# A change to a kernel

A Trainium2 kernel in raw Bass. Each change is traced through the code before it is run; then its result is given, and at the end why.

## The inputs

From the reference program:

~~~python
kernel_name = 'mk_flamingo_gated_d1_seqx_r4_59b707'
~~~

The reference program's inputs, by name, type and shape:

~~~text
x: float32 [4, 512, 256]
ctx_1024: float32 [4, 512, 256]
g_xattn: float32 [1]
g_ffn: float32 [1]
L0_xattn_wq: float32 [256, 256]
L0_xattn_bq: float32 [256]
L0_xattn_wk: float32 [256, 256]
L0_xattn_bk: float32 [256]
L0_xattn_wv: float32 [256, 256]
L0_xattn_bv: float32 [256]
L0_ffn_Wq: float32 [256, 256]
L0_ffn_Wk_c: float32 [256, 64]
L0_ffn_Wv_c: float32 [256, 64]
L0_ffn_Wk: float32 [64, 256]
L0_ffn_Wv: float32 [64, 256]
L0_ffn_Wo: float32 [256, 256]
L0_ffn_W_shared_in: float32 [256, 1024]
L0_ffn_W_shared_out: float32 [512, 256]
L0_ffn_W1_shared: float32 [256, 1024]
L0_ffn_W2_experts: float32 [8, 512, 256]
L0_ffn_Wg_gate: float32 [256, 2]
L0_ffn_We_gate: float32 [256, 8]
L0_ffn_group_bias: float32 [2]
L0_ffn_expert_bias: float32 [8]
L0_ffn_norm1_w: float32 [256]
L0_ffn_norm2_w: float32 [256]
~~~

## The kernel

This version passes the check below. Parts that the changes do not touch are left out, as marked.

~~~python
from contextlib import ExitStack
import numpy as np
import concourse.bass as bass
from concourse import mybir
F32 = mybir.dt.float32
BF16 = mybir.dt.bfloat16
I32 = mybir.dt.int32
U32 = mybir.dt.uint32
ALU = mybir.AluOpType
ACT = mybir.ActivationFunctionType
AX = mybir.AxisListType
P = 128
# ... lines 13 to 27 left out
def flamingo_block(nc, x, ctx_in, g_xattn, g_ffn, wq, bq, wk, bk, wv, bv,
                   f_wq, f_wkc, f_wvc, f_wk, f_wv, f_wo, f_in, f_out, f_w1, f_w2,
                   f_gg, f_ge, f_gb, f_eb, n1, n2, rope, out):
    B, L, D = x.shape
    NH = 16
    DH = D // NH
    TT = L // P
# ... lines 35 to 42 left out
    NT = B * TT
    NPAIR = EPG * (EPG - 1) // 2
    NCLS = NGRP * NPAIR
    NSTAGE = 4
    META = D + 8
# ... lines 48 to 153 left out
    LAST += [("base", 0), ("borders",)] + [("base", t_) for t_ in range(1, NT)]
    for name_, *at_ in LAST:
# ... lines 156 to 171 left out
        else:
            take_end("base", at_, "V")
# ... lines 174 to 178 left out
    def end_emptied(name, t):
        k = EAT[name, t]
        who = ETILES[k][2]
        return who, sum(w == who for _, _, w in ETILES[:k + 1])
    es = ExitStack()
    with es:
# ... lines 185 to 208 left out
        before_ = sb("before", [P, P], F32)
# ... lines 210 to 232 left out
        srows = mix[:, 0:NT * META].rearrange("p (t c) -> p t c", t=NT)
# ... lines 234 to 248 left out
        scale_ = sb("scale", [P, 2 * NN, TT], F32)
        shift_ = sb("shift", [P, 2 * NN, TT], F32)
        mhalf = sb("mhalf", [P, TT], F32)
# ... lines 252 to 272 left out
        tmp = sb("tmp", [P, 4 * NT * NCLS], F32)
# ... lines 274 to 285 left out
        ssq = sb("ssq", [P, NT], F32)
        rs = sb("rs", [P, NT], F32)
# ... lines 288 to 339 left out
        s_ev = sem("end_tile_emptied_by_dve")
# ... lines 341 to 355 left out
        s_ss = sem("squares_summed")
        s_rs = sem("result_scale_ready")
# ... lines 358 to 377 left out
        def gate_done(k):
            name, b, p = GATES[k]
            return end_emptied(f"{name}{b}", 2 * p + 1)[1]
        def gate_half(k):
            name, b, p = GATES[k]
            return end_emptied(f"{name}{b}", 2 * p)[1]
# ... lines 384 to 389 left out
        def _(sp):
# ... lines 391 to 428 left out
            def stack(n):
# ... lines 430 to 432 left out
                def put(X, part, ready):
                    sp.wait_ge(ready[X], n + 1)
# ... lines 435 to 453 left out
                ready = (s_p0, s_p1, s_spl)
                if n == 0:
                    for part in range(NPART):
                        put(1, part, ready[part])
                    put(0, 0, ready[0])
                    sp.wait_ge(s_scr[1], SCR[1])
                    keys(0)
                    put(0, 1, ready[1])
                    put(0, 2, ready[2])
# ... lines 463 to 472 left out
                if n == 1:
                    for X in (1, 0):
                        for part in range(NPART):
                            put(X, part, ready[part])
                else:
                    for part in range(NPART):
                        put(0, part, ready[part])
                        put(1, part, ready[part])
# ... lines 481 to 511 left out
            for b in range(B):
                if b:
                    sp.wait_ge(s_srt[b - 1], 16)
                sp.dma_start(srows[:, b * TT:(b + 1) * TT, :], tiles_of(scrf, b)[:, :, 0:META]).then_inc(s_srt[b], 16)
# ... lines 516 to 526 left out
        def _(pool):
            k = [0]
            def link(ins):
                k[0] += 1
                ins.then_inc(s_pool, 1)
                pool.wait_ge(s_pool, k[0])
# ... lines 533 to 535 left out
            for m in (identf, identb):
                pool.affine_select(out=m[:], in_=m[:], compare_op=ALU.not_equal, fill=1.0, base=0,
                                   pattern=[[-1, P]], channel_multiplier=1).then_inc(s_id, 1)
            link(pool.memset(mhalf[:], -0.5))
            def row_scale(b, kind):
# ... lines 541 to 546 left out
                pool.tensor_tensor(mean[:], st[:, :, 1], st[:, :, 4], ALU.add)
                link(pool.tensor_tensor(nvar[:], st[:, :, 2], st[:, :, 5], ALU.add))
                pool.tensor_tensor(mdif[:], mdif[:], mdif[:], ALU.mult)
                pool.tensor_scalar(mean[:], mean[:], -0.5, None, ALU.mult)
                link(pool.tensor_scalar(nvar[:], nvar[:], 1.0 / D, 1e-5 if layer else 1e-6, ALU.mult, ALU.add))
                link(pool.tensor_scalar(mdif[:], mdif[:], 0.25, None, ALU.mult))
                link(pool.tensor_tensor(nvar[:], nvar[:], mdif[:], ALU.add))
                if not layer:
                    link(pool.tensor_tensor(mdif[:], mean[:], mean[:], ALU.mult))
                    link(pool.tensor_tensor(nvar[:], nvar[:], mdif[:], ALU.add))
                link(pool.tensor_tensor(sc, nvar[:], mhalf[:], ALU.pow))
                if layer:
                    link(pool.tensor_tensor(shift_[:, 2 * e + b % 2], mean[:], sc, ALU.mult))
                pool.sem_inc(s_ny[kind], 1)
            def rotated_sum(m, X):
                pool.wait_ge(s_rot[X], SELF_NO[m])
                link(pool.tensor_tensor(qk[X][:], qk[X][:], rb[X], ALU.add))
# ... lines 564 to 573 left out
            def add_heads(b, g):
# ... lines 575 to 578 left out
                link(pool.tensor_scalar(heads, heads, tg[:, 0:1], None, ALU.mult))
                link(pool.tensor_tensor(xs, xs, heads, ALU.add))
                if g == NG - 1:
                    pool.sem_inc(s_x1, 1)
            def stats(m):
                kind, b = INST[m]
                row_scale(b, "x" if kind == "c" else "x1")
            def constants():
                cells = NT * NCLS
                half = cells // 2
                pool.memset(before_[:], 1.0).then_inc(s_cst, 1)
                pool.memset(ones[:], 1.0).then_inc(s_cst, 1)
                pool.memset(upto[:], 1.0).then_inc(s_cst, 1)
                pool.wait_ge(s_cst, 4)
                pool.affine_select(out=before_[:], in_=before_[:], compare_op=ALU.is_gt, fill=0.0, base=0,
                                   pattern=[[1, P]], channel_multiplier=-1).then_inc(s_cst, 1)
                for i in range(2):
                    pool.affine_select(out=upto[:, i, 0:cells], in_=upto[:, i, 0:cells], compare_op=ALU.is_gt, fill=0.0,
                                       base=-half * i, pattern=[[1, cells]], channel_multiplier=-1).then_inc(s_cst, 1)
                    pool.affine_select(out=upto[:, i, cells:], in_=upto[:, i, cells:], compare_op=ALU.is_gt, fill=0.0,
                                       base=-half * i, pattern=[[NT, NCLS]], channel_multiplier=-1).then_inc(s_cst, 1)
                pool.iota(tstart[:], pattern=[[P, NT]], base=0, channel_multiplier=0,
                          allow_small_or_imprecise_dtypes=True).then_inc(s_cst, 1)
                pool.iota(runno[:], pattern=[[1, 8]], base=1, channel_multiplier=0,
                          allow_small_or_imprecise_dtypes=True).then_inc(s_cst, 1)
                pool.iota(rows[:, :, D + 4], pattern=[[P, NT]], base=0, channel_multiplier=1,
                          allow_small_or_imprecise_dtypes=True).then_inc(s_cst, 1)
                pool.memset(rows[:, :, D + 5:META], 0.0).then_inc(s_cst, 1)
                pool.memset(tabs[:, 0:4, :], 0.0).then_inc(s_cst, 1)
                pool.wait_ge(s_cst, 14)
                for lane in range(2):
                    e = 0
                    for r, c in enumerate(STARTS[lane]):
                        end = STARTS[lane][r + 1] if r + 1 < len(STARTS[lane]) else NCLS
                        pool.memset(tabs[:, lane, c:c + 1], 1.0).then_inc(s_cst, 1)
                        pool.memset(tabs[:, 4 + lane, c:end], float(r + 1)).then_inc(s_cst, 1)
                        pool.memset(tabs[:, 2 + lane, c:c + 1], float(CLASSES[c][lane] - e)).then_inc(s_cst, 1)
                        e = CLASSES[c][lane]
            stats(0)
            for i in range(2):
                pool.memset(stacks[96:P, 1, i * NG // 2:(i + 1) * NG // 2], 1.0).then_inc(s_one, 1)
            pool.wait_ge(s_one, 2)
            stats(1)
            for X in (1, 0):
                rest(1, X)
                third_part(1, X)
            pool.wait_ge(s_tg, 1)
            pool.memset(fg[:, :, NR:RW], 0.0).then_inc(s_cst, 1)
            constants()
            for n in range(NI):
                for g in range(NG):
                    gi = n * NG + g
                    for s in range(STEPS):
                        if s == AT_HEADS and gi > 0 and group_inst(gi - 1)[0] == "c":
                            add_heads(group_inst(gi - 1)[1], (gi - 1) % NG)
                        for what, m, i in HOOKS.get((n, g, s), []):
                            if what == "stats":
                                stats(m)
                            elif what == "sum":
                                rotated_sum(m, i)
                            elif what == "rest":
                                rest(m, i)
                            elif what == "part2":
                                third_part(m, i)
                            elif what == "fastats":
                                row_scale(m, "y")
            row_scale(B - 1, "y")
            def spread(dst, tile, source, done):
                pool.indirect_dma_start(dst[:], bass.IndirectOffsetOnAxis(ap=place[:, tile:tile + 1], axis=0), source, None).then_inc(done, 16)
            pool.wait_ge(s_plc, 1)
            for t in range(NT):
                spread(scrf, t, rows[:, t, :], s_scf)
            for b in range(B):
                for j in range(b * TT // 2, (b + 1) * TT // 2):
                    pool.wait_ge(s_ea, end_emptied(f"fout{b}", j % (TT // 2))[1])
                    for t in range(2):
                        spread(scrs, 2 * j + t, held[:, j % NSTAGE, t * D:(t + 1) * D], s_scs[j % NSTAGE])
            pool.wait_ge(s_ssh, 16 * B)
            for b in range(B):
                pool.wait_ge(s_srt[b], 16)
                pool.wait_ge(s_ef, EAT[f"sorted{b}", CT - 1] + 1)
                y = srows[:, b * TT:(b + 1) * TT, 0:D]
# ... lines 661 to 667 stand in the diff
                pool.indirect_dma_start(outs, bass.IndirectOffsetOnAxis(ap=tok[:, t:t + 1], axis=0),
                                        ostage[:, t % 8, :], None).then_inc(s_st[t % 8], 16)
            for t in range(NT):
                if t == NT - 1:
                    store(t - 1)
                result_scale(t)
                if 0 < t < NT - 1:
                    store(t - 1)
            store(NT - 1)
        @block.scalar
        def _(act):
            for X, b_ in ((1, bk), (0, bq)):
                for o in range(2):
                    act.dma_start(bqk[:, X, o:o + 1], b_.rearrange("(h o d) -> o d h", h=NH, o=2)[o],
                                  allow_slow_non_contiguous=True).then_inc(s_wb, 16)
            act.dma_start(bv_bc[:], bv.unsqueeze(0).to_broadcast([P, D])).then_inc(s_bv, 16)
            act.wait_ge(s_pool, 1)
            nc.scalar.activation(tg[:], mhalf[:, 0:2], ACT.Tanh)
            def copy_values(gi):
                act.wait_ge(s_pv, TT * (gi + 1))
                if gi:
                    act.wait_ge(s_rf, turned[gi - 1])
                nc.scalar.activation(oT[:], ps[:, 6, :], ACT.Copy).then_inc(s_oc, 1)
            def max_turned(gi):
                act.wait_ge(s_mtf, gi + 1)
                ge(act, s_mrow, (gi - 1) * 16)
                nc.scalar.activation(mTs[:, gi % 2, :], slot_bank(("turned", gi))[:, 0:P // 2].bitcast(BF16)[0:MROWS, :],
                                     ACT.Copy).then_inc(s_mts, 1)
            def max_rows(gi):
                act.wait_ge(s_mts, gi + 1)
                act.dma_start(qs[STK:KROWS, gi % NG, :, :], mTs[:, gi % 2, :]).then_inc(s_mrow, 16)
            def normalise(m, half):
                kind, b = INST[m]
                norm = "x" if kind == "c" else "x1"
                e = 2 * NORMS.index(norm) + b % 2
                act.wait_ge(s_ny[norm], b + 1)
                for tt in (2 * half, 2 * half + 1):
                    last = nc.scalar.activation(src[b][:, tt, :], xin[b][:, tt, :], ACT.Identity,
                                                bias=shift_[:, e, tt:tt + 1], scale=scale_[:, e, tt:tt + 1])
                last.then_inc(s_src, 1)
            def full(key):
                act.wait_ge(s_tf, FILLED[key])
                return slot_bank(key)
            def first_part(m, X):
                if INST[m][0] == "c":
                    act.wait_ge(s_ta, EMPTIED["proj", m, 5 + 2 * X][1])
                else:
                    act.wait_ge(s_sum[X], SELF_NO[m])
                ge(act, s_scr[X], m * SCR[X])
                nc.scalar.activation(parts[X][:, 0], qk[X][:], ACT.Copy).then_inc(s_p0[X], 1)
            def second_part(m, X):
                act.wait_ge(s_r0[X], m + 1)
                nc.scalar.activation(parts[X][:, 1], qk[X][:], ACT.Copy).then_inc(s_p1[X], 1)
            def cross_tile(m, t):
                key = ("proj", m, t)
                if t < 2 * CT:
                    nc.scalar.activation((nT, cT)[t // CT][:, t % CT, :], full(key), ACT.Copy).then_inc(s_ta, 1)
                elif t < 8:
                    X, o = divmod(t - 4, 2)
                    if o == 0:
                        ge(act, s_spl[X], m)
                    nc.scalar.activation(qk[X][:, o, :], full(key), ACT.Identity, bias=bqk[:, X, o:o + 1]).then_inc(s_ta, 1)
            def self_tile(m, t):
                key = ("proj", m, t)
                if t < CT:
                    nc.scalar.activation(nT[:, t, :], full(key), ACT.Copy).then_inc(s_ta, 1)
                elif t == 4:
                    nc.scalar.activation(cT[:, 0, :], full(key), ACT.Copy).then_inc(s_ta, 1)
                elif t >= 7:
                    if t == 7:
                        act.wait_ge(s_pv, (m - 1) * KTS)
                    h = t - 7
                    v = full(key).rearrange("p (t h d) -> p t h d", t=2, h=NH)
                    nc.scalar.activation(vp[m % 2][:, 2 * h:2 * h + 2, :, 0:DH], v, ACT.Copy).then_inc(s_ta, 1)
                    if t == 8:
                        act.wait_ge(s_ta, EMPTIED[key][1])
                        act.sem_inc(s_vp, 1)
            def begin_parts(m, X):
                ge(act, s_scr[X], m * SCR[X])
                for o in range(2):
# ... lines 748 to 767 left out
                    elif t == 4:
                        second_part(1, 1)
            def turned_attention(b, t):
                nc.scalar.activation(nT[:, t, :], full(("fa", b, t)), ACT.Copy).then_inc(s_ta, 1)
            begin()
            act.wait_ge(s_ws, 16 * N_SMALL)
            nc.scalar.activation(tg[:], gates[:], ACT.Tanh).then_inc(s_tg, 1)
            begin_second()
            act.wait_ge(s_wt, 3)
            max_turned(0)
            max_rows(0)
            first_part(1, 0)
            for n in range(NI):
                for g in range(NG):
                    gi = n * NG + g
                    for s in range(STEPS):
                        u = gi * STEPS + s
                        kt = gi * TT + s // HG
                        act.wait_ge(s_sT, u + 1)
                        if s % HG == 0 and kt >= PROB_SLOTS:
                            act.wait_ge(s_pv, kt - PROB_SLOTS + 1)
                        nc.scalar.activation(prob[:, kt % PROB_SLOTS, s % HG, :], slot_bank(("unit", u)),
                                             ACT.Exp, scale=SC).then_inc(s_exp, 1)
                        if (gi, s) == (0, AT_COPY):
                            second_part(1, 0)
                        if s == AT_COPY and gi > 0:
                            copy_values(gi - 1)
                        if s == AT_MAX and gi + 1 < GROUPS:
                            max_turned(gi + 1)
                        if s == AT_ROWS and gi + 1 < GROUPS:
                            max_rows(gi + 1)
                        for what, m, i in HOOKS.get((n, g, s), []):
                            if what == "norm":
                                normalise(m, i)
                            elif what == "empty" and OWNER[INST[m][0]][i] == "A":
                                (cross_tile if INST[m][0] == "c" else self_tile)(m, i)
                            elif what == "part0":
                                first_part(m, i)
                            elif what == "part1":
                                second_part(m, i)
                            elif what == "faempty" and OWNER["fa"][i] == "A":
                                turned_attention(m, i)
            copy_values(GROUPS - 1)
            def end_full(name, t):
                act.wait_ge(s_ef, EAT[name, t] + 1)
                return end_bank(name, t)
            def end_turn(name, b):
                for c in range(CT):
                    nc.scalar.activation(xT[b][:, c, :], end_full(f"{name}{b}", c), ACT.Copy).then_inc(s_ea, 1)
            def tanh(k, name, b, p):
                if k >= 4:
                    act.wait_ge(s_ev, gate_half(k - 4))
                nc.scalar.activation(th[k % 4], end_full(f"{name}{b}", 2 * p), ACT.Tanh, scale=0.5).then_inc(s_th, 1)
            def held_shared(b):
                for h in range(TT // 2):
                    j = b * TT // 2 + h
                    if j >= NSTAGE:
                        act.wait_ge(s_scs[j % NSTAGE], 32 * (j // NSTAGE))
                    nc.scalar.activation(held[:, j % NSTAGE, :], end_full(f"fout{b}", h), ACT.Copy).then_inc(s_ea, 1)
            for name, *at in LAST:
                if name in ("turn", "sorted"):
                    end_turn(name, *at)
                elif name in ("nets", "routed"):
                    for p in range(HT):
                        if at[1] <= 2 * p < at[2]:
                            tanh((B * (name == "routed") + at[0]) * HT + p, name, at[0], p)
                    if (name, at[0]) == ("nets", 1) and at[2] == NETT:
                        act.wait_ge(s_zr, 1)
                        nc.scalar.activation(ez[:], zr[:], ACT.Exp).then_inc(s_ez, 1)
                elif name == "router":
                    nc.scalar.activation(oT[:], end_full("router", 0), ACT.Copy).then_inc(s_ea, 1)
                elif name == "fa":
                    for c in range(CT):
                        nc.scalar.activation(nT[:, c, :], end_full("fa", c), ACT.Copy).then_inc(s_ea, 1)
                elif name == "fout":
                    held_shared(*at)
            act.wait_ge(s_run, 1)
            act.wait_ge(s_ev, gate_done(2 * B * HT - 1))
            for j, c in enumerate(COPIES):
                if j >= 4:
# ... lines 848 to 853 stand in the diff
            def mark(ins):
                k[0] += 1
                ins.then_inc(s_dve, 1)
            def settle():
                dve.wait_ge(s_dve, k[0])
            def link(ins):
                mark(ins)
                settle()
            def ready(s):
                settle()
                dve.sem_inc(s, 1)
            V = nc.vector
            V.memset(m2[:], 0.0).then_inc(s_ini, 1)
            V.memset(ps[:, 6, :], 0.0).then_inc(s_ini, 1)
            V.memset(oh[:, NT * NCLS:], 0.0).then_inc(s_ini, 1)
            V.memset(vp[0][:, :, :, DH:VM], 1.0).then_inc(s_ini, 1)
            V.memset(vp[1][:, :, :, DH:VM], 1.0).then_inc(s_ini, 1)
            for e in range(EPG):
                V.memset(rank0[:, :, :, e:e + 1], float(e)).then_inc(s_ini, 1)
            def weight(j, n):
                dve.wait_ge(s_wt, n)
                w_ = ps[:, 2 + j, :].rearrange("p (c n) -> p c n", c=CT)
                if j == 2:
                    V.tensor_copy(wT[:, j], w_).then_inc(s_wtd, 1)
                    return
                for c in range(CT):
                    V.tensor_copy(wT[:, j, c].rearrange("p (d h) -> p d h", h=NH),
                                  w_[:, c].rearrange("p (h d) -> p d h", h=NH)).then_inc(s_wtd, 1)
            def setup():
                dve.wait_ge(s_ws, 16 * N_SMALL)
                dve.wait_ge(s_tg, 1)
                V.tensor_scalar(n2_bc[:], n2_bc[:], tg[:, 1:2], None, ALU.mult).then_inc(s_ini, 1)
                for w_, raw in [(fq[:, c_, :], hT[:, 0, c_ * D:(c_ + 1) * D]) for c_ in range(CT)] + [(fkv[0:DC, :], hT[0:DC, 1, 0:D])]:
                    for f in range(2):
                        V.tensor_copy(w_[:, f * P:(f + 1) * P].rearrange("p (j h) -> p j h", h=NH),
                                      raw.rearrange("p (h j f) -> p f j h", f=2, j=DH // 2)[:, f]).then_inc(s_ini, 1)
                dve.wait_ge(s_ini, 5 + EPG + 1 + 6)
                dve.sem_inc(s_set, 1)
            def statistics(b, kind, t):
                ge(dve, s_ny[kind], b)
                for tt in range(TT):
                    mark(V.bn_stats(bst[:, NORMS.index(kind), tt, :], t[:, tt, :]))
                ready(s_bst[kind])
            def scaled(b, kind, dst, t, w):
                e = 2 * NORMS.index(kind) + b % 2
                dve.wait_ge(s_ny[kind], b + 1)
                for tt in range(TT):
                    mark(V.scalar_tensor_tensor(out=dst[:, tt, :], in0=t[:, tt, :], scalar=scale_[:, e, tt:tt + 1], in1=w[:],
                                                op0=ALU.mult, op1=ALU.mult))
                settle()
            def stats(m):
                kind, b = INST[m]
                if kind == "c":
                    dve.wait_ge(s_ldx[b], 16)
                else:
                    dve.wait_ge(s_x1, b + 1)
                statistics(b, "x" if kind == "c" else "x1", xin[b])
            def rest_of(m, X):
                dve.wait_ge(s_p0[X], m + 1)
                link(V.tensor_tensor(qk[X][:], qk[X][:], parts[X][:, 0], ALU.subtract))
                dve.sem_inc(s_r0[X], 1)
            def later_parts(X):
                link(V.tensor_copy(parts[X][:, 1], qk[X][:]))
                dve.sem_inc(s_p1[X], 1)
                link(V.tensor_tensor(parts[X][:, 2], qk[X][:], parts[X][:, 1], ALU.subtract))
                dve.sem_inc(s_spl[X], 1)
            def full(key):
                dve.wait_ge(s_tf, FILLED[key])
                return slot_bank(key)
            def cross_values(m, h):
                if h == 0:
                    ge(dve, s_pv, (m - 1) * KTS)
                v = full(("proj", m, 8 + h)).rearrange("p (t h d) -> p t h d", t=2, h=NH)
                for t in range(2):
                    ins = V.tensor_tensor(vp[m % 2][:, 2 * h + t, :, 0:DH], v[:, t],
                                          bv_bc[:].rearrange("p (h d) -> p h d", h=NH), ALU.add)
                    if t:
                        ins.then_inc(s_tv, 1)
                    else:
                        mark(ins)
                if h:
                    dve.wait_ge(s_tv, EMPTIED["proj", m, 9][1])
                    ready(s_vp)
            def rotate(m, X, half):
                t = 2 + 3 * X + half
                if half == 0:
                    ge(dve, s_spl[X], m)
                    e = full(("proj", m, t))
                    mark(V.tensor_tensor(qk[X][:, 0, :], e, rope_sb[:, 0, :], ALU.mult))
                    V.tensor_tensor(qk[X][:, 1, :], e, rope_sb[:, 1, :], ALU.mult).then_inc(s_tv, 1)
                else:
                    o = full(("proj", m, t))
                    mark(V.scalar_tensor_tensor(out=rb[X][:, 0, :], in0=o, scalar=-1.0, in1=rope_sb[:, 1, :],
                                                op0=ALU.mult, op1=ALU.mult))
                    V.tensor_tensor(rb[X][:, 1, :], o, rope_sb[:, 0, :], ALU.mult).then_inc(s_tv, 1)
                    dve.wait_ge(s_tv, EMPTIED["proj", m, t][1])
                    ready(s_rot[X])
            def sum_of(m, X):
                dve.wait_ge(s_rot[X], SELF_NO[m])
                link(V.tensor_tensor(qk[X][:], qk[X][:], rb[X], ALU.add))
# ... lines 954 to 966 left out
            def begin_rest(m, X):
                ge(dve, s_spl[X], m)
                for o in range(2):
                    dve.wait_ge(s_p0[X] if o else s_hp[X], m + 1)
                    V.scalar_tensor_tensor(out=qk[X][:, o, :], in0=full(("proj", m, 4 + 2 * X + o)), scalar=bqk[:, X, o:o + 1],
                                           in1=parts[X][:, 0, o, :], op0=ALU.add, op1=ALU.subtract).then_inc(s_tv, 1)
# ... lines 973 to 981 left out
            def add_tile(y, h, tile):
                yy = y[:, 2 * h:2 * h + 2, :]
                return V.tensor_tensor(yy, yy, tile.rearrange("p (t n) -> p t n", t=2), ALU.add)
# ... lines 985 to 993 left out
            def row_max(q):
# ... lines 995 to 1000 left out
                if p + 1 == PAIRS // NG:
# ... lines 1002 to 1007 left out
                    mark(V.tensor_tensor(o[:, 1], m, o[:, 0], ALU.subtract))
                    ready(s_m2)
            def heads_out(gi):
# ... lines 1011 to 1018 left out
                V.tensor_tensor(sa[b % 2][:, :, g * HG * DH:(g + 1) * HG * DH].rearrange("p t (h d) -> p t h d", h=HG),
                                o[:, :, :, 0:DH], rec[:].unsqueeze(3).to_broadcast([P, TT, HG, DH]), ALU.mult).then_inc(s_re, 1)
# ... lines 1021 to 1070 left out
            def end_settle(name, t):
                dve.wait_ge(s_ev, end_emptied(name, t)[1])
# ... lines 1073 to 1075 left out
            def route_logits():
                logits = end_full("logits", 0).rearrange("p (t b n) -> p b t n", t=TT, b=B)[:, :, :, 0:NR]
                V.tensor_tensor(lg[:].rearrange("p (b t) n -> p b t n", b=B), logits,
                                gb_bc[:].unsqueeze(1).unsqueeze(1).to_broadcast([P, B, TT, NR]), ALU.add).then_inc(s_ev, 1)
            def route_shift():
                end_settle("logits", 0)
                mark(V.tensor_tensor(gmx[:], lg[:, :, 0:1], lg[:, :, 1:2], ALU.max))
                link(V.tensor_reduce(emx[:], el, AX.X, ALU.max))
                mark(V.tensor_tensor(zr[:, :, 0:NGRP], lg[:, :, 0:NGRP], gmx[:].to_broadcast([P, NT, NGRP]), ALU.subtract))
                mark(V.tensor_tensor(zr[:, :, NGRP:NR].rearrange("p t (g e) -> p t g e", g=NGRP), el,
                                     emx[:].unsqueeze(3).to_broadcast([P, NT, NGRP, EPG]), ALU.subtract))
                ready(s_zr)
            def route_group():
                dve.wait_ge(s_ez, 1)
                mark(V.tensor_reduce(esum[:], ee, AX.X, ALU.add))
                mark(V.tensor_tensor(gsum[:], ez[:, :, 0:1], ez[:, :, 1:2], ALU.add))
                mark(V.tensor_tensor(gtop[:], ez[:, :, 0:1], ez[:, :, 1:2], ALU.max))
                mark(V.tensor_tensor(gm[:, :, 1:2], ez[:, :, 1:2], ez[:, :, 0:1], ALU.is_gt))
                link(V.tensor_copy(rank[:], rank0[:].to_broadcast([P, NT, NGRP, EPG])))
                mark(V.reciprocal(esum[:], esum[:]))
                mark(V.reciprocal(gsum[:], gsum[:]))
                link(V.tensor_scalar(gm[:, :, 0:1], gm[:, :, 1:2], -1.0, 1.0, ALU.mult, ALU.add))
                mark(V.tensor_tensor(gtop[:], gtop[:], gsum[:], ALU.mult))
                link(V.tensor_tensor(gsel[:], gm[:], esum[:], ALU.mult))
                link(V.tensor_tensor(gsel[:], gsel[:], gtop[:].to_broadcast([P, NT, NGRP]), ALU.mult))
            def route_rank(d):
                link(V.tensor_tensor(cmp[:, :, :, 0:EPG - d], ee[:, :, :, d:EPG], ee[:, :, :, 0:EPG - d], ALU.is_gt))
                link(V.tensor_tensor(rank[:, :, :, 0:EPG - d], rank[:, :, :, 0:EPG - d], cmp[:, :, :, 0:EPG - d], ALU.add))
                link(V.tensor_tensor(rank[:, :, :, d:EPG], rank[:, :, :, d:EPG], cmp[:, :, :, 0:EPG - d], ALU.subtract))
            def route_weights():
                link(V.tensor_scalar(rank[:], rank[:], 1.5, None, ALU.is_lt))
                mark(V.tensor_tensor(cmp[:], rank[:], gm[:].unsqueeze(3).to_broadcast([P, NT, NGRP, EPG]), ALU.mult))
                link(V.tensor_tensor(we[:], rank[:], ee, ALU.mult))
                link(V.tensor_tensor(we[:], we[:], gsel[:].unsqueeze(3).to_broadcast([P, NT, NGRP, EPG]), ALU.mult))
            def classes():
                for j, (x0, x1) in enumerate(ORDER):
                    mark(V.tensor_tensor(ohc[:, j::NPAIR, :].rearrange("p g t -> p t g"), cmp[:, :, :, x0], cmp[:, :, :, x1], ALU.mult))
                ready(s_oh)
            def lanes():
                one, three, a, b = (wab[:, i] for i in range(4))
                mark(V.tensor_tensor(one, we[:, :, :, 1], rank[:, :, :, 0], ALU.mult))
                link(V.tensor_tensor(three, we[:, :, :, 3], rank[:, :, :, 2], ALU.mult))
                mark(V.tensor_tensor(a, we[:, :, :, 1], one, ALU.subtract))
                link(V.tensor_tensor(b, we[:, :, :, 3], three, ALU.subtract))
                mark(V.tensor_tensor(a, a, three, ALU.add))
                link(V.tensor_tensor(b, b, one, ALU.add))
                mark(V.tensor_tensor(a, a, we[:, :, :, 0], ALU.add))
                link(V.tensor_tensor(b, b, we[:, :, :, 2], ALU.add))
                mark(V.tensor_tensor(rows[:, :, D], a[:, :, 0], a[:, :, 1], ALU.add))
                mark(V.tensor_tensor(rows[:, :, D + 1], b[:, :, 0], b[:, :, 1], ALU.add))
            def run_numbers():
                dve.wait_ge(s_cst, N_CST)
                n = 2 * NCLS * NT
                t = tmp[:, 0:n].rearrange("p (x c t) -> p x c t", x=2, c=NCLS)
                link(V.tensor_tensor(t, ohc.unsqueeze(1).to_broadcast([P, 2, NCLS, NT]),
                                     tabs[:, 4:6, :].unsqueeze(3).to_broadcast([P, 2, NCLS, NT]), ALU.mult))
                link(V.tensor_reduce(rows[:, :, D + 2:D + 4].rearrange("p t x -> p x t"), t.rearrange("p x c t -> p x t c"), AX.X, ALU.add))
            def totals():
                o = end_full("totals", 0)[0:NT * NCLS // 2, 0:2 * P]
                V.tensor_copy(totb[:], o.rearrange("p (i j) -> p i j", i=2)).then_inc(s_ev, 1)
                end_settle("totals", 0)
                dve.sem_inc(s_tot, 1)
            def places():
                o = end_full("places", 0)
                t = tmp[:, 0:NCLS * NT].rearrange("p (c t) -> p c t", c=NCLS)
                link(V.tensor_tensor(t, ohc, o[:, 0:NCLS * NT].rearrange("p (c t) -> p c t", c=NCLS), ALU.mult))
                link(V.tensor_reduce(placef[:], t.rearrange("p c t -> p t c"), AX.X, ALU.add))
                mark(V.tensor_copy(place[:], placef[:]))
                V.tensor_copy(bs[:], o[:, NCLS * NT:NCLS * NT + NCLS]).then_inc(s_ev, 1)
                ready(s_plc)
            def runs():
                end_settle("places", 0)
                link(V.tensor_tensor(leq[:], tstart[:].unsqueeze(2).to_broadcast([P, NT, NCLS]),
                                     bs[:].unsqueeze(1).to_broadcast([P, NT, NCLS]), ALU.is_ge))
                link(V.tensor_scalar(bs[:], bs[:], float(NT * P - 1), None, ALU.min))
                t = tmp[:].rearrange("p (x t c) -> p x t c", x=4, t=NT)
                mark(V.tensor_tensor(t, leq[:].unsqueeze(1).to_broadcast([P, 4, NT, NCLS]),
                                     tabs[:, 0:4, :].unsqueeze(2).to_broadcast([P, 4, NT, NCLS]), ALU.mult))
                link(V.tensor_copy(btile[:], bs[:]))
                mark(V.tensor_reduce(rbe[:], t, AX.X, ALU.add))
                link(V.tensor_scalar(btile[:], btile[:], 7, None, ALU.logical_shift_right))
                mark(V.tensor_copy(ebase[:], rbe[:, 2:4, :]))
                ready(s_run)
            def sorted_weights():
                for b in range(B):
                    dve.wait_ge(s_srt[b], 16)
                wv, rn = srows[:, :, D:D + 2], srows[:, :, D + 2:D + 4]
                mark(V.tensor_copy(tok[:], srows[:, :, D + 4]))
                link(V.tensor_tensor(wb[:], rn, rbe[:, 0:2, :].rearrange("p x t -> p t x"), ALU.is_equal))
                link(V.tensor_tensor(wb[:], wb[:], wv, ALU.mult))
                link(V.tensor_tensor(wrest[:], wv, wb[:], ALU.subtract))
                for lane in range(2):
                    t = tmp[:, 0:8 * NT].rearrange("p (r t) -> p r t", r=8)
                    link(V.tensor_tensor(t, rn[:, :, lane].unsqueeze(1).to_broadcast([P, 8, NT]),
                                         runno[:].unsqueeze(2).to_broadcast([P, 8, NT]), ALU.is_equal))
                    link(V.tensor_tensor(t, t, wrest[:, :, lane].unsqueeze(1).to_broadcast([P, 8, NT]), ALU.mult))
                    link(V.tensor_reduce(wsel[:, lane, :], t, AX.X, ALU.add))
            def gate(k):
                name, b, p = GATES[k]
                dve.wait_ge(s_th, k + 1)
                if k:
                    dve.wait_ge(s_ev, gate_done(k - 1))
                V.scalar_tensor_tensor(out=uu[:, k % 2, :], in0=th[k % 4], scalar=1.0, in1=end_full(f"{name}{b}", 2 * p),
                                       op0=ALU.add, op1=ALU.mult).then_inc(s_ev, 1)
                end_settle(f"{name}{b}", 2 * p)
                V.scalar_tensor_tensor(out=hS[:, b * TT:(b + 1) * TT, p, :], in0=uu[:, k % 2, :].rearrange("p (t j) -> p t j", t=TT),
                                       scalar=0.5, in1=end_full(f"{name}{b}", 2 * p + 1).rearrange("p (t j) -> p t j", t=TT),
                                       op0=ALU.mult, op1=ALU.mult).then_inc(s_ev, 1)
            def border(j):
                r = end_full("borders", j)
                for i in range(2):
                    c, lane = BORDERS[2 * j + i]
                    at = dve.value_load(btile[0:1, c:c + 1], min_val=0, max_val=NT - 1)
                    y = srows[:, bass.ds(at, 1), 0:D].rearrange("p o c -> p (o c)")
                    x = RUN[lane][c] - 1
                    ins = V.scalar_tensor_tensor(out=y, in0=r[:, i * D:(i + 1) * D], scalar=wsel[:, lane, x:x + 1], in1=y,
                                                 op0=ALU.mult, op1=ALU.add)
                    if i:
                        ins.then_inc(s_ev, 1)
                        end_settle("borders", j)
                    else:
                        link(ins)
            def base(t):
                r = end_full("base", t)
                y = srows[:, t, 0:D]
                first = V.scalar_tensor_tensor(out=y, in0=r[:, 0:D], scalar=wb[:, t, 0:1], in1=y, op0=ALU.mult, op1=ALU.add)
                if t < NT - 1:
                    link(first)
                else:
                    first.then_inc(s_ev, 1)
                    end_settle("base", t)
# ... lines 1207 to 1217 stand in the diff
                    for i in range(NSTAGE):
                        dve.wait_ge(s_scs[i], 16 * NT // NSTAGE)
                    dve.wait_ge(s_sx1, 16 * B)
                mark(V.tensor_tensor(ostage[:, t % 8, :], y, n2_bc[:], ALU.mult))
            def finish(t):
                o = ostage[:, t % 8, :]
                dve.wait_ge(s_rs, t + 1)
                settle()
                mark(V.scalar_tensor_tensor(out=o, in0=o, scalar=rs[:, t:t + 1], in1=xin[t // TT][:, t % TT, :],
                                            op0=ALU.mult, op1=ALU.add))
                ready(s_fin)
            gate(0)
            gate(1)
            for h in range(TT // 2):
                add_tile(src[B - 1], h, end_full("fo", h)).then_inc(s_ev, 1)
            end_settle("fo", 1)
            statistics(B - 1, "y", src[B - 1])
            gate(2)
            norm_y(B - 1)
            gate(3)
            gate(4)
            gate(5)
            route_logits()
            route_shift()
            gate(6)
            route_group()
            route_rank(1)
            route_rank(2)
            route_rank(3)
            route_weights()
            classes()
            gate(7)
            lanes()
            gate(8)
            run_numbers()
            gate(9)
            totals()
            gate(10)
            gate(11)
            places()
            for k_ in range(12, 16):
                gate(k_)
            runs()
            for k_ in range(16, 2 * B * HT):
                gate(k_)
                if k_ == 24:
                    sorted_weights()
            settle()
            dve.wait_ge(s_run, 1)
            dve.wait_ge(s_y, B)
# ... lines 1268 to 1274 stand in the diff
                    finish(t - 1)
# ... lines 1276 to 1282 stand in the diff
            MM, TR = nc.tensor.matmul, nc.tensor.transpose
            def turn_weight(j):
                pe.wait_ge(s_wn[j], 16)
                for c in range(CT):
                    for o in range(CT):
                        last = TR(ps[:, 2 + j, c * D + o * P:c * D + (o + 1) * P], WRAW[j][:, o, c * P:(c + 1) * P], identf[:])
                last.then_inc(s_wt, 1)
            slots = [0]
            waited = {"A": 0, "V": 0}
            def emptied(key):
                if key[0] == "unit":
                    pe.wait_ge(s_exp, key[1] + 1)
                elif key[0] == "turned":
                    pe.wait_ge(s_mts, key[1] + 1)
                else:
                    who, count = EMPTIED[key]
                    if count > waited[who]:
                        waited[who] = count
                        pe.wait_ge(s_ta if who == "A" else s_tv, count)
            def take(key):
                if key in ASIDE:
                    return slot_bank(key)
                k = slots[0]
                slots[0] += 1
                assert SLOTS[k] == key
                if k >= 3:
                    emptied(SLOTS[k - 3])
                return slot_bank(key)
            def turn(o, t, c):
                for tt in range(TT):
                    last = TR(o[:, tt * P:(tt + 1) * P], t[:, tt, c * P:(c + 1) * P], identf[:])
                return last
            def product(o, terms):
                for j, (w, r) in enumerate(terms):
                    last = MM(o, w, r, start=(j == 0), stop=(j == len(terms) - 1))
                return last
            def row_tile(o, h, w, r, rows):
                for t in range(2):
                    tt = 2 * h + t
                    last = product(o[:, t * D:(t + 1) * D], [(w[:, c, tt * P:(tt + 1) * P], r[:, c, :]) for c in range(rows)])
                return last
            def cross_tile(m, t):
                b = INST[m][1]
                o = take(("proj", m, t))
                if t < CT:
                    if t == 0:
                        pe.wait_ge(s_src, 2 * (m + 1))
                    last = turn(o, src[b], t)
                elif t < 2 * CT:
                    if t == CT:
                        pe.wait_ge(s_ldc[b], 16)
                    last = turn(o, sa[1] if b == 1 else ctxs, t - CT)
                elif t < 8:
                    X, f = divmod(t - 4, 2)
                    emptied(("proj", m, 1 + 2 * X))
                    if m == 0:
                        pe.wait_ge(s_wtd, CT if X else 2 * CT)
                    r = (nT, cT)[X]
                    last = product(o, [(wT[:, X, c, f * P:(f + 1) * P], r[:, c, :]) for c in range(CT)])
                else:
                    emptied(("proj", m, 3))
                    if m == 0:
                        pe.wait_ge(s_wtd, 2 * CT + 1)
                    last = row_tile(o, t - 8, cT, wT[:, 2], CT)
                last.then_inc(s_tf, 1)
            def self_tile(m, t):
                b = INST[m][1]
                o = take(("proj", m, t))
                if t < CT:
                    if t == 0:
                        pe.wait_ge(s_set, 1)
                        pe.wait_ge(s_w, 16 * N_LARGE)
                        pe.wait_ge(s_src, 2 * (m + 1))
                    last = turn(o, src[b], t)
                elif t < 4:
                    emptied(("proj", m, 1))
                    f = t - 2
                    last = product(o, [(fq[:, c, f * P:(f + 1) * P], nT[:, c, :]) for c in range(CT)])
                elif t == 4:
                    emptied(("proj", m, 1))
# ... lines 1363 to 1508 left out
            def end_empty(k):
                name, t, who = ETILES[k]
                pe.wait_ge(s_ea if who == "A" else s_ev, end_emptied(name, t)[1])
# ... lines 1512 to 1528 left out
            def sorted_turn(b):
                pe.wait_ge(s_srt[b], 16)
                for c in range(CT):
                    turn(end_take(f"sorted{b}", c), srows[:, b * TT:(b + 1) * TT, :], c).then_inc(s_ef, 1)
# ... lines 1533 to 1594 left out
            def base(t):
# ... lines 1596 to 1600 left out
                o = end_take("base", t)
# ... lines 1602 to 1610 left out
            for name, *at in LAST:
# ... lines 1612 to 1637 left out
                else:
                    base(*at)
# ... lines 1640 to 1656 left out
    B, L, D = given["x"].shape
# ... lines 1658 to 1665 left out
~~~

## The check

Each version is built for the chip and then run in the instruction-level simulator with its race detector on. The run must end, and the outputs must be finite and agree with the reference within bounds. A version can fail by a data race, a semaphore race, a deadlock, NaN or inf, wrong values, a read of memory that it has not written, or a refusal by the build. The simulator fills memory that was never written with NaN and refuses most reads of bytes that still belong to an earlier tile.

## Change 1, to the kernel above

~~~diff
--- before.py
+++ after.py
@@ -661,7 +661,7 @@
                 pool.tensor_tensor(y, y, src[b], ALU.add).then_inc(s_y, 1)
             def result_scale(t):
                 pool.wait_ge(s_ss, t + 1)
-                pool.tensor_tensor(rs[:, t:t + 1], ssq[:, t:t + 1], mhalf[:, 0:1], ALU.pow).then_inc(s_rs, 1)
+                pool.tensor_scalar(rs[:, t:t + 1], ssq[:, t:t + 1], 1e-6, -0.5, ALU.add, ALU.pow).then_inc(s_rs, 1)
             outs = out.rearrange("b l c -> (b l) c")
             def store(t):
                 pool.wait_ge(s_fin, t + 1)
@@ -848,6 +848,10 @@
                     act.wait_ge(s_ef, BORDER_USED[COPIES[j - 4]])
                 at = act.value_load(btile[0:1, c:c + 1], min_val=0, max_val=NT - 1)
                 nc.scalar.activation(hb[j % 4], hS[:, bass.ds(at, 1)].rearrange("p o c j -> p (o c) j"), ACT.Copy).then_inc(s_hb, 1)
+            for t in range(NT):
+                act.wait_ge(s_ev, end_emptied(*(("base", t) if t < NT - 1 else ("last", 0)))[1])
+                nc.scalar.activation(tmp[:, 0:D], srows[:, t, 0:D], ACT.Square, scale=1.0 / D ** 0.5,
+                                     accum_out=ssq[:, t:t + 1]).then_inc(s_ss, 1)
         @block.vector
         def _(dve):
             k = [0]
@@ -1207,11 +1211,8 @@
                     r = end_full("last", 0)
                 V.scalar_tensor_tensor(out=y, in0=r[:, D:2 * D], scalar=wb[:, t, 1:2], in1=y, op0=ALU.mult, op1=ALU.add).then_inc(s_ev, 1)
                 end_settle(*(("base", t) if t < NT - 1 else ("last", 0)))
-            def squares(t):
+            def weighted(t):
                 y = srows[:, t, 0:D]
-                mark(V.tensor_tensor_reduce(out=tmp[:, 0:D], in0=y, in1=y, scale=1.0 / D, scalar=1e-6, op0=ALU.mult, op1=ALU.add,
-                                            accum_out=ssq[:, t:t + 1]))
-                ready(s_ss)
                 if t >= 8:
                     dve.wait_ge(s_st[t % 8], 16 * (t // 8))
                 elif t == 0:
@@ -1268,7 +1269,7 @@
             base(0)
             for j in range(len(BORDERS) // 2):
                 border(j)
-            squares(0)
+            weighted(0)
             for t in range(1, NT):
                 if t < NT - 1:
                     base(t)
@@ -1276,7 +1277,7 @@
                 else:
                     finish(t - 1)
                     base(t)
-                squares(t)
+                weighted(t)
             finish(NT - 1)
         @block.tensor
         def _(pe):
~~~

### Trace

1. Hunks in order.
- `result_scale`: Pool's `tensor_tensor(... mhalf ..., pow)` becomes `tensor_scalar(rs, ssq, 1e-6, -0.5, add, pow)`; touches `rs`, `ssq`, `s_rs`.
- ACT tail: a loop over `NT` tiles waits on `s_ev`, reads `srows[:, t, 0:D]`, writes `tmp[:, 0:D]` and `ssq[:, t]`, increments `s_ss`.
- DVE `squares` becomes `weighted`: the `tensor_tensor_reduce` and its `ready(s_ss)` go, the `ostage` product stays.
- Two call sites are renamed: after the borders for tile 0, after `base(t)` for the others.

2. Sizes. A bank holds 512 fp32 and is viewed as `"p (t n) -> p t n", t=2` against rows of D, so D = 256. `turn` fills 128-column pieces for TT tiles of one bank, so TT = 4. The gate schedule runs to `2 * B * HT` and must pass `k_ == 24`. ACT issues `ez` after the second `nets` batch, and its `tanh(k)` needs gate k-4, while DVE needs `ez` after gate 6. Thus 2·HT-1-4 ≤ 6, which HT = 4 meets, and B = 4 gives 32 gates. NT = 16 is consistent with these lines. `NCLS` is 2 groups × 6 pairs = 12, as `EPG` is 4 by `route_rank(1..3)`.

3. Arithmetic. Is the mean square the same? Square with `scale=1.0 / D ** 0.5` gives y²/D per element, and the accumulator sums it. Pool adds 1e-6 and raises to -0.5. The old version put 1e-6 in the reduction's `scalar`. The values agree.

4. Operand legality. Pool touches only SBUF: `ssq` and `rs`. Two-op `tensor_scalar` on Pool already occurs (`1.0 / D, ..., mult, add`), and `pow` occurs there in `tensor_tensor`. The pair add/pow is new; the Trainium skill does not say anything against it. ACT's SBUF input, output and accumulator output are described as legal by the ScalarE activation tables page of the Trainium skill. `Square` is listed as an activation function.

5. `tmp`. Its size is 4·16·12 = 768 fp32, so 256 columns fit. The last DVE users are the reductions in `sorted_weights`, each ended by `link`, which waits for completion. They precede `base(0)`'s increment of `s_ev`, for which ACT waits. DVE no longer writes `tmp` afterwards. ACT writes it 16 times itself and nobody reads it; the Trainium skill gives ACT a strict FIFO queue. The kernel also writes `tg` twice from ACT without a wait between them that names the first write. No cross-engine access remains on `tmp`.

6. `ssq`, `s_ss`, `s_rs`. Only ACT now increments `s_ss`, once per tile in order; Pool waits for t+1. At t = 0, 7 and 15 the thresholds are 1, 8 and 16. The increment belongs to the producing activation. DVE's `finish(t)` waits for `s_rs` ≥ t+1. No stray increment remains in `weighted`.

7. Deadlock? ACT's square t needs only DVE's `s_ev` for `base(t)`. DVE needs `rs` of t-1 in `finish(t-1)`, after `base(t-1)`. At the last trip `finish(14)` precedes `base(15)`; square 14 needs only `base(14)`. For tile 15 ACT waits for `("last", 0)`, which `base(15)` increments before `finish(15)`. The chain closes without a cycle.

8. Does the lost `ready` leave a DVE hazard? `weighted(t)` reads `y` after `end_settle` in `base(t)`, or after the last border's `end_settle`. `finish` calls `settle()` before it reads `o`. These are ordered.

9. Is `srows[:, t]` final when ACT reads it? For t ≥ 1, `base(t)` follows every border in DVE's order, and its `end_settle` follows its second update. The remaining operation on `y` is a read by `weighted`. These tiles close.

10. Tile 0 differs. `LAST` is `("base", 0), ("borders",)`, then `base` 1 onward, and DVE runs `base(0)`, then all `border(j)`, then `weighted(0)`. Could the threshold for `("base", 0)` already include the borders? `base(0)` itself calls `end_settle("base", 0)` before any border; a threshold including them would hang DVE there. So the count is met before `border(0)` starts.

11. What does a border write? `at = dve.value_load(btile...)` with `min_val=0`, then `y = srows[:, bass.ds(at, 1), 0:D]` as both input and output. `btile` is the class start shifted right by 7. If a border class starts before row 128, `at` is 0 and the border updates exactly the tile ACT is squaring. `sorted_weights`' run weights are added there after `base(0)`.

12. Does another ACT wait cover it? ACT's copy loop ends with waits `s_ef, BORDER_USED[COPIES[j - 4]]`, a matmul-filled count, lagging four copies. Filled is not emptied: PE may fill ahead into free end banks, and the bank count is in left-out lines. The last copies' border results are certainly still unwaited by ACT. No printed line makes ACT wait for `end_emptied("borders", ...)` before square 0. The old `squares(0)` sat after the border loop, whose `end_settle` waits in DVE's queue supplied that order.

13. Does the overlap occur in the run? With 2048 tokens over 12 classes the mean is about 171, so class 1 begins in tile 0 when class 0 has fewer than 128 tokens, quite possible for an uneven router. The counts depend on left-out inputs. If the detector takes a dynamic slice over its whole permitted range, the overlap exists whatever the data. If no border lands in tile 0 and concrete addresses are used, the version survives. Values could also be wrong from a partial sum, but the race report would come first.

14. Weighing. Arithmetic, `tmp`, `ssq`, the counts and tiles 1 to 15 hold. The fault is ACT's read of `srows[:, 0, 0:D]`, ordered only after `base(0)` and not after DVE's border writes, whose range admits tile 0. The forecast is a data race, held back by the unseen class counts.

Verdict before the run: it fails with a data race (chance of passing: 33 in 100).

### Result

The version was refused by the build.

~~~text
AssertionError: tensor_scalar on nc.gpsimd: op0=add and op1=pow must each be one of bypass, add, subtract, mult, max, min, is_equal, is_gt, is_ge, is_le, is_lt, the Pool engine's TENSOR_SCALAR op set (neuron-cc: NCC_IXCG966 "Instruction engine check failed (Pool)"; a bit-vector op pair is a Vector-engine-only form there, NCC_IBIR766). not_equal and the bit-vector ops run on nc.vector.tensor_scalar; divide, pow, mod and abs_max on neither engine's tensor_scalar
  line 1664, in kernel: flamingo_block(nc, *args)
  line 526, in flamingo_block: @block.gpsimd
  line 673, in _: result_scale(t)
  line 664, in result_scale: pool.tensor_scalar(rs[:, t:t + 1], ssq[:, t:t + 1], 1e-6, -0.5, ALU.add, ALU.pow).then_inc(s_rs, 1)
~~~

## Trying a fix

The message refuses `result_scale(t)` at the first traced `tensor_scalar` with `op0=add` and `op1=pow`: `nc.gpsimd` takes `add` there, but not `pow`. The change set this off by replacing a `tensor_tensor` power against `mhalf`, a form the build accepted before. The other printed Pool `tensor_scalar` calls use only `mult` and `add`. A repair must keep the 1e-6 that left with the DVE reduction, so Pool adds it first, waits through `link`, then raises `rs` to `mhalf`. The refusal also hides the ordering fault of steps 10 to 12: square 0 waits only for `("base", 0)`, while `border(j)` may still write `srows[:, 0]`. ACT's first wait must name the last borders tile. Waiting at the reader keeps DVE's order untouched.

~~~diff
--- before.py
+++ after.py
@@ -662,5 +662,6 @@
             def result_scale(t):
                 pool.wait_ge(s_ss, t + 1)
-                pool.tensor_scalar(rs[:, t:t + 1], ssq[:, t:t + 1], 1e-6, -0.5, ALU.add, ALU.pow).then_inc(s_rs, 1)
+                link(pool.tensor_scalar(rs[:, t:t + 1], ssq[:, t:t + 1], 1e-6, None, ALU.add))
+                pool.tensor_tensor(rs[:, t:t + 1], rs[:, t:t + 1], mhalf[:, 0:1], ALU.pow).then_inc(s_rs, 1)
             outs = out.rearrange("b l c -> (b l) c")
             def store(t):
@@ -850,5 +851,8 @@
                 nc.scalar.activation(hb[j % 4], hS[:, bass.ds(at, 1)].rearrange("p o c j -> p (o c) j"), ACT.Copy).then_inc(s_hb, 1)
             for t in range(NT):
-                act.wait_ge(s_ev, end_emptied(*(("base", t) if t < NT - 1 else ("last", 0)))[1])
+                done = ("base", t) if t < NT - 1 else ("last", 0)
+                if t == 0:
+                    done = ("borders", len(BORDERS) // 2 - 1)
+                act.wait_ge(s_ev, end_emptied(*done)[1])
                 nc.scalar.activation(tmp[:, 0:D], srows[:, t, 0:D], ACT.Square, scale=1.0 / D ** 0.5,
                                      accum_out=ssq[:, t:t + 1]).then_inc(s_ss, 1)
~~~

Pool now uses a single `add` and the earlier `tensor_tensor` power, with a completed wait between them. ACT waits for the count that DVE's own last `end_settle("borders", j)` uses, so every border write precedes square 0. PE's border inputs were copied earlier in ACT's queue, so no cycle appears. The remaining risks are ACT's repeated unread writes to `tmp`, the accumulator form, and the left-out tile order. Chance of passing: 83 in 100.

The patched version failed with a data race.

~~~text
RaceCondition: Single-core race (core 0)
WRITE(tmp) without proper synchronization with prior op WRITE(tmp) which is Activation instruction #805, but this WRITE is only synchronized with Activation instructions through #804.
Prior Instruction I-3213 : ACT Activation wait:S[end_tile_emptied_by_dve]>=76 out=[dt.float32@tmp_set:[[768, 128], [1, 256]], dt.float32@ssq_set:[[16, 128], [1, 1]]] in=[dt.float32@mix_set:[[5248, 128], [1, 256]], 0, 0.0625, 0] func=ActivationFunctionType.Square  update:S[squares_summed]++1
Current Instruction I-3215 : ACT Activation wait:S[end_tile_emptied_by_dve]>=77 out=[dt.float32@tmp_set:[[768, 128], [1, 256]], dt.float32@ssq_set+1:[[16, 128], [1, 1]]] in=[dt.float32@mix_set+264:[[5248, 128], [1, 256]], 0, 0.0625, 0] func=ActivationFunctionType.Square  update:S[squares_summed]++1
~~~

### A second try, on top of the first

The refusal is gone and no race on `srows` is reported; another fault that the refusal hid now shows. The prior instruction I-3213 is square 0: it waits for `s_ev` of 76, writes 256 columns of `tmp` and one of `ssq`, and increments `s_ss`. The current I-3215 is square 1: its wait of 77 and its input offset 264, which is `META`, fit `base(1)`. It writes the same `tmp` columns. DVE's counts tell ACT nothing of square 0's completion, so ACT is synchronized only through #804, not #805. Step 5's argument from queue order does not satisfy the check. The change set this off by giving all 16 squares one scratch area without a wait. Each later square must wait for `s_ss` of t, the completion of its predecessor; sixteen separate areas do not fit in 768 columns.

~~~diff
--- before.py
+++ after.py
@@ -854,4 +854,6 @@
                 if t == 0:
                     done = ("borders", len(BORDERS) // 2 - 1)
+                else:
+                    act.wait_ge(s_ss, t)
                 act.wait_ge(s_ev, end_emptied(*done)[1])
                 nc.scalar.activation(tmp[:, 0:D], srows[:, t, 0:D], ACT.Square, scale=1.0 / D ** 0.5,
~~~

Before square t, exactly t increments of `s_ss` have been issued, all by earlier squares, so the wait can be met and orders every earlier write of `tmp`. It depends on nothing in Pool or DVE and adds no cycle. Pool's waits on `s_ss` stay safe because each further increment follows the counted ones. A fault later in the tail, at `ssq`, `rs` or the outputs, could still show, but the printed waits order those accesses. Chance of passing: 90 in 100.

The patched version passed the check.

The passing run confirms `add` then `pow` against `mhalf`, and the wait between writes of `tmp`; the patched version was not run on a chip. It cures the refusal. The borders wait had no run of its own and is not proven. That PE's border work needs nothing later in ACT's queue rests on left-out lines; the run's end bears it out. The `s_ss` wait removes the reported pair, but nobody reads what the squares write to `tmp`, so the order of those writes cannot change an output. "must wait for `s_ss` of t" is too strong: 768 columns hold three areas of 256, so a lagging wait would also do.

## Why change 1 failed

The deciding rule comes from the builder's message: an operation that Pool takes in `tensor_tensor` need not be in its `tensor_scalar` set. Before the change, `mhalf` supplied the exponent as a tensor.

The second rule is the race detector's: two activations that write the same bytes need a wait or an explicit drain between them from which the first one's completion follows, although one engine issues both. `ready(s_ss)` gave that before, because its `settle()` waited on DVE for each reduction before the next wrote `tmp`. The move to ACT lost it.

On a chip. The build refuses this version, so no program exists and nothing reaches a chip.

The trace in hindsight. Step 4 is false: it passed the pair add/pow because it had found no rule against it. The printed code hinted otherwise: `row_scale` multiplies and adds in `tensor_scalar`, then takes the power in a separate `pool.tensor_tensor(sc, nvar[:], mhalf[:], ALU.pow)`. No printed `tensor_scalar` of the original kernel uses `pow`.

Step 5 closed the rewrites of `tmp` by ACT's FIFO order, which the check does not take for completion. The first patched run reported exactly these writes. That nobody reads `tmp` did not excuse them. Step 14 is false where it lets `tmp` hold and names the read of `srows` as the one fault.

Steps 10 to 12 rest on printed lines: ACT's first square waited only for `base(0)`, while a border's permitted range admits tile 0. Both patched runs already had the borders wait, so neither shows whether the race forecast there would have been reported without it.

To carry over. When an edit folds a power into a Pool `tensor_scalar`, check each op against that instruction's own set. An op accepted in Pool's `tensor_tensor` is no evidence that `tensor_scalar` takes it. When work moves to another engine, carry over the ordering that protected its scratch area, or give the writes areas of their own, even if nobody reads them.
